# A change to a kernel

A Trainium2 kernel in Tile for eight cores. Each change is traced through the code before it is run; then its result is given, and at the end why.

## The inputs

From the reference program:

~~~python
kernel_name = 'mk_xattn_seq_d1_seqx_r4_4a12cb'
~~~

The reference program's inputs, by name, type and shape, before any split over the cores:

~~~text
x: bfloat16 [4, 512, 320]
ctx_2048: bfloat16 [4, 512, 512]
fside_Bx4x4_0: bfloat16 [4, 4, 4]
L0_xattn_w_q: bfloat16 [320, 320]
L0_xattn_w_k: bfloat16 [512, 320]
L0_xattn_w_v: bfloat16 [512, 320]
L0_xattn_w_k_ip: bfloat16 [512, 320]
L0_xattn_w_v_ip: bfloat16 [512, 320]
L0_xattn_w_out: bfloat16 [320, 320]
L0_xattn_b_out: bfloat16 [320]
~~~

## The kernel

This version passes the check below.

~~~python
from contextlib import ExitStack
import ml_dtypes
import numpy as np
import concourse.bass as bass
import concourse.tile as tile
from concourse import mybir
BF = mybir.dt.bfloat16
F32 = mybir.dt.float32
ALU = mybir.AluOpType
ACTF = mybir.ActivationFunctionType
SHIFT = 25.0
HEADS = (7, 7, 6)
H0 = (0, 7, 14)
ROWS = (112, 112, 96)
MASKV = 200.0
ORDER = ((0, 0), (1, 0), (0, 1), (0, 2), (1, 1), (1, 2))
C_ID, C_MM, C_SELK, C_END = 0, 128, 256, 264
F_GX, F_GY, F_SC, F_BOUND, F_TM, F_IM, F_BD, F_END = 0, 32, 64, 68, 69, 70, 71, 78
def input_shard_spec():
    ab = ("core_a", "core_b")
    return {
        "x": (ab, "hbm", None),
        "ctx_2048": (ab, None, None),
        "fside_Bx4x4_0": (ab, None, None),
    }
def bc(ap, dims):
    return bass.AP(tensor=ap.tensor, offset=ap.offset, ap=[list(ap.ap[0])] + [list(d) for d in dims])
def tables():
    a = np.zeros((128, C_END), np.float32)
    a[:, C_ID:C_ID + 128] = np.eye(128)
    a[0:4, C_MM + 112] = MASKV
    for m in range(4):
        a[m, C_MM + 113 + m] = -MASKV
        a[32, C_MM + 113 + m] = MASKV
    a[112, C_SELK:C_SELK + 4] = -MASKV
    for m in range(4):
        a[113 + m, C_SELK + 4 + m] = -MASKV
    f = np.zeros((128, F_END), np.float32)
    f[:, F_GX:F_GX + 32] = np.arange(32)
    f[:, F_GY:F_GY + 16] = np.arange(16)
    f[:, F_SC:F_SC + 4] = (31.0, 15.0, 31.0, 15.0)
    f[:, F_BOUND] = 3.0e38
    f[112, F_BOUND] = MASKV
    f[0:120, F_TM] = 1.0
    f[120:128, F_IM] = 1.0
    for h in range(7):
        f[16 * h:16 * h + 16, F_BD + h] = 1.0
        f[112:128, F_BD + h] = 1.0
    return a.astype(ml_dtypes.bfloat16), f
def kernel(tc, ins, outs):
    nc = tc.nc
    x, ctx, fs = ins["x"], ins["ctx_2048"], ins["fside_Bx4x4_0"]
    w_q, w_k, w_v = ins["L0_xattn_w_q"], ins["L0_xattn_w_k"], ins["L0_xattn_w_v"]
    w_ki, w_vi, w_o, b_o = (ins["L0_xattn_w_k_ip"], ins["L0_xattn_w_v_ip"], ins["L0_xattn_w_out"], ins["L0_xattn_b_out"])
    out = outs[0]
    ta, tf = tables()
    tab_a = nc.inline_tensor(ta, name="tab_a")
    tab_f = nc.inline_tensor(tf, name="tab_f")
    with ExitStack() as es:
        cp = es.enter_context(tc.sbuf_pool(name="const", bufs=1))
        ptp = es.enter_context(tc.sbuf_pool(name="probs", bufs=24))
        wp = es.enter_context(tc.sbuf_pool(name="work", bufs=3))
        ps_s = es.enter_context(tc.psum_pool(name="ps_s", bufs=2))
        ps_a = es.enter_context(tc.psum_pool(name="ps_a", bufs=2))
        ps_m = es.enter_context(tc.psum_pool(name="ps_m", bufs=2))
        E = mybir.EngineType
        es.enter_context(tc.manual_schedule(engines={E.PE, E.Activation, E.DVE, E.SP}))
        ca = cp.tile([128, C_END], BF, name="ca")
        cf = cp.tile([128, F_END], F32, name="cf")
        bb = cp.tile([8, 4], BF, name="bb")
        x_sb = cp.tile([128, 2, 320], BF, name="x_sb")
        wq_sb = [cp.tile([112, 2, 320], BF, name="wq_sb0"), cp.tile([96, 320], BF, name="wq_sb1")]
        cx = [cp.tile([128, 2, 512], BF, name=f"cx{i}") for i in range(2)]
        wk_sb = cp.tile([128, 4, 320], BF, name="wk_sb")
        wki_sb = cp.tile([128, 4, 320], BF, name="wki_sb")
        wv_sb = cp.tile([128, 4, 320], BF, name="wv_sb")
        wvi_sb = cp.tile([128, 4, 320], BF, name="wvi_sb")
        wo_sb = [cp.tile([112, 2, 320], BF, name="wo_sb0"), cp.tile([96, 320], BF, name="wo_sb1")]
        bias_sb = cp.tile([128, 320], BF, name="bias_sb")
        ld = nc.sync.dma_start
        cv = ctx[0].rearrange("(k p) n -> p k n", p=128)
        r128 = lambda w: w.rearrange("(k p) n -> p k n", p=128)
        nc.gpsimd.dma_start(out=bb[0:4, :], in_=fs[0])
        nc.scalar.dma_start(out=ca[:], in_=tab_a[:, :])
        nc.scalar.dma_start(out=cf[:], in_=tab_f[:, :])
        ld(out=x_sb[:], in_=x[0].rearrange("(k p) n -> p k n", p=128))
        ld(out=cx[0][:], in_=cv[:, 0:2, :])
        ld(out=wq_sb[0][:], in_=w_q[0:224, :].rearrange("(k p) n -> p k n", p=112))
        ld(out=wq_sb[1][:], in_=w_q[224:320, :])
        ld(out=wk_sb[:], in_=r128(w_k))
        ld(out=cx[1][:], in_=cv[:, 2:4, :])
        ld(out=wki_sb[:], in_=r128(w_ki))
        ld(out=wv_sb[:], in_=r128(w_v))
        ld(out=wvi_sb[:], in_=r128(w_vi))
        ld(out=wo_sb[0][:], in_=w_o[0:224, :].rearrange("(k p) n -> p k n", p=112))
        ld(out=wo_sb[1][:], in_=w_o[224:320, :])
        ld(out=bias_sb[:], in_=bass.AP(tensor=b_o[:].tensor, offset=0, ap=[[0, 128], [1, 320]]))
        pid = nc.gpsimd.partition_id()
        half = pid % 2
        wqk = lambda k, a, b: wq_sb[0][:, k, a:b] if k < 2 else wq_sb[1][:, a:b]
        wok = lambda k: wo_sb[0][:, k, :] if k < 2 else wo_sb[1][:, :]
        ident = ca[:, C_ID:C_ID + 128]
        wz = cp.tile([128, 512], BF, name="wz")
        nc.vector.memset(wz[:], 0.0)
        scr = cp.tile([128, 1], F32, name="scr")
        nc.scalar.activation(out=scr[:], in_=wz[:, 0:1], func=ACTF.Exp, bias=0.0, scale=1.0)
        def warm(n):
            w = ps_a.tile([128, 512], F32, name="warm", tag="a")
            for _ in range(n):
                nc.tensor.matmul(w[:], wz[:, 0:128], wz[:], start=True, stop=True)
        warm(6)
        inside = cp.tile([128, 256], BF, name="inside")
        nc.gpsimd.memset(inside[:], 0.0)
        nc.gpsimd.memset(inside[32:33, :], 1.0)
        bx = cp.tile([4, 4], F32, name="bx")
        ge = cp.tile([4, 64], F32, name="ge")
        le = cp.tile([4, 64], F32, name="le")
        grid = cf[0:4, F_GX:F_GX + 64].rearrange("p (a b) -> p a b", a=2)
        nc.vector.tensor_tensor(out=bx[:], in0=bb[0:4, :], in1=cf[0:4, F_SC:F_SC + 4], op=ALU.mult)
        for dst, lo, op in ((ge, 0, ALU.is_ge), (le, 2, ALU.is_le)):
            nc.vector.tensor_tensor(out=dst[:].rearrange("p (a b) -> p a b", a=2), in0=grid, in1=bc(bx[:, lo:lo + 2], [[1, 2], [0, 32]]), op=op)
        nc.vector.tensor_tensor(out=ge[:], in0=ge[:], in1=le[:], op=ALU.mult)
        gys = cp.tile([4, 8], F32, name="gys")
        nc.gpsimd.tensor_copy(out=gys[:], in_=ge[:, bass.ds(half * 8 + 32, 8)])
        nc.gpsimd.tensor_tensor(
            out=inside[0:4, :].rearrange("p (a b) -> p a b", a=8),
            in0=bc(gys[:], [[1, 8], [0, 32]]),
            in1=bc(ge[:, 0:32], [[0, 8], [1, 32]]), op=ALU.mult)
        bdf = cp.tile([128, 7, 128], BF, name="bdf")
        nc.gpsimd.tensor_copy(out=bdf[:], in_=bc(cf[:, F_BD:F_BD + 7], [[1, 7], [0, 128]]))
        KT = [[cp.tile([128, 256], BF, name=f"KT{c}{hf}") for hf in range(2)] for c in range(3)]
        for c in range(3):
            for hf in range(2):
                nc.gpsimd.memset(KT[c][hf][96:128, :], 0.0)
        for c in range(3):
            nc.gpsimd.tensor_copy(out=KT[c][1][96:128, 248:256], in_=ca[96:128, C_SELK:C_SELK + 8])
        Va = [cp.tile([128, 20, 17 if kb < 3 else 34], BF, name=f"Va{kb}") for kb in range(4)]
        for kb in range(3):
            nc.gpsimd.memset(Va[kb][:, :, 16:17], 1.0)
        nc.gpsimd.tensor_copy(out=Va[3][:, :, 16:17], in_=bc(cf[:, F_TM:F_TM + 1], [[0, 20], [0, 1]]))
        nc.gpsimd.tensor_copy(out=Va[3][:, :, 33:34], in_=bc(cf[:, F_IM:F_IM + 1], [[0, 20], [0, 1]]))
        tmask = cf[:, F_TM:F_TM + 1]
        imask = cf[:, F_IM:F_IM + 1]
        xT = [cp.tile([112, 2, 256], BF, name="xT0"), cp.tile([96, 256], BF, name="xT1")]
        pxt = ps_s.tile([128, 3, 256], BF, name="pxt", tag="s")
        for k in range(3):
            for qb in range(2):
                nc.tensor.transpose(pxt[0:ROWS[k], k, qb * 128:(qb + 1) * 128], x_sb[:, qb, 112 * k:112 * k + ROWS[k]], ident)
        nc.scalar.copy(out=xT[0][:], in_=pxt[0:112, 0:2, :])
        nc.vector.tensor_copy(out=xT[1][:], in_=pxt[0:96, 2, :])
        xTk = lambda k: xT[0][:, k, :] if k < 2 else xT[1][:]
        ctxT = [cp.tile([128, 4, 256], BF, name=f"ctxT{hf}") for hf in range(2)]
        def do_ctx(hf):
            for j in range(2):
                pt = ps_s.tile([128, 4, 128], BF, name="ptc", tag="s")
                for ct in range(4):
                    nc.tensor.transpose(pt[:, ct, :], cx[hf][:, j, ct * 128:(ct + 1) * 128], ident)
                eng = nc.vector.tensor_copy if j == 0 else nc.scalar.copy
                eng(out=ctxT[hf][:, :, j * 128:(j + 1) * 128], in_=pt[:])
        qbd = [[cp.tile([128, 7, 128], BF, name=f"qbd{c}{qb}") for qb in range(2)] for c in range(3)]
        qs = [cp.tile([128, 256], BF, name=f"qs{c}") for c in range(3)]
        def do_q(c):
            m, o = ROWS[c], 16 * H0[c]
            pq = ps_m.tile([128, 256], F32, name="pq", tag="m")
            nc.tensor.matmul(pq[:], ca[:, C_MM:C_MM + 128], inside[:], start=True, stop=False, skip_group_check=True)
            for k in range(3):
                nc.tensor.matmul(pq[0:m, :], wqk(k, o, o + m), xTk(k), start=False, stop=(k == 2), skip_group_check=True)
            nc.vector.tensor_scalar(out=qs[c][:], in0=pq[:], scalar1=cf[:, F_BOUND:F_BOUND + 1], scalar2=None, op0=ALU.min)
        def spread_q(c, qb):
            nh = HEADS[c]
            nc.vector.tensor_tensor(out=qbd[c][qb][:, 0:nh, :], in0=bc(qs[c][:, qb * 128:(qb + 1) * 128], [[0, nh], [1, 128]]), in1=bdf[:, 0:nh, :], op=ALU.mult)
        def do_k(c, hf, eng):
            m, o = ROWS[c], 16 * H0[c]
            n = 256 if hf == 0 else 248
            pk = ps_m.tile([112, 256], F32, name="pk", tag="m")
            for ct in range(4):
                nc.tensor.matmul(pk[0:m, 0:n], wk_sb[:, ct, o:o + m], ctxT[hf][:, ct, 0:n], start=(ct == 0), stop=(ct == 3))
            if hf == 1:
                for ct in range(4):
                    nc.tensor.matmul(pk[0:m, 248:256], wki_sb[:, ct, o:o + m], ctxT[1][:, ct, 248:256], start=(ct == 0), stop=(ct == 3))
            eng(out=KT[c][hf][0:m, :], in_=pk[0:m, :])
        def do_v(kb):
            pv = ps_m.tile([128, 320], F32, name="pv", tag="m")
            cT = ctxT[kb // 2][:, :, (kb % 2) * 128:(kb % 2) * 128 + 128]
            for ct in range(4):
                nc.tensor.matmul(pv[:], cT[:, ct, :], wv_sb[:, ct, :], start=(ct == 0), stop=(ct == 3))
            src = pv[:].rearrange("p (h d) -> p h d", d=16)
            if kb < 3:
                nc.vector.tensor_copy(out=Va[kb][:, :, 0:16], in_=src)
            else:
                nc.vector.tensor_scalar(out=Va[3][:, :, 0:16], in0=src, scalar1=tmask, scalar2=None, op0=ALU.mult)
        def do_vi():
            pvi = ps_m.tile([128, 320], F32, name="pvi", tag="m")
            for ct in range(4):
                nc.tensor.matmul(pvi[:], ctxT[1][:, ct, 128:256], wvi_sb[:, ct, :], start=(ct == 0), stop=(ct == 3))
            nc.vector.tensor_scalar(out=Va[3][:, :, 17:33], in0=pvi[:].rearrange("p (h d) -> p h d", d=16), scalar1=imask, scalar2=None, op0=ALU.mult)
        xb = cp.tile([128, 2, 320], F32, name="xb")
        for qb in range(2):
            nc.gpsimd.tensor_tensor(out=xb[:, qb, :], in0=x_sb[:, qb, :], in1=bias_sb[:], op=ALU.add)
        y = [cp.tile([128, 320], BF, name=f"y{qb}") for qb in range(2)]
        every = [cp.tile([128, 8, 320], BF, name=f"every{qb}") for qb in range(2)]
        aT = [[cp.tile([112, 128], BF, name=f"aT{qb}{c}") for c in range(3)] for qb in range(2)]
        probs = {}
        def scores(qb, c, kc):
            nh = HEADS[c]
            s = ps_s.tile([128, 1024], F32, name="s", tag="s")
            kt = KT[c][kc // 2][:, (kc % 2) * 128:(kc % 2) * 128 + 128]
            for (a, b) in ((0, 4), (4, nh)):
                nc.tensor.matmul(s[:, a * 128:b * 128], kt, qbd[c][qb][:, a:b, :].rearrange("p h q -> p (h q)"), start=True, stop=True)
            pt = ptp.tile([128, 896], BF, name="pt", tag="pt")
            nc.scalar.activation(out=pt[:, 0:nh * 128], in_=s[:, 0:nh * 128], func=ACTF.Exp, bias=-SHIFT, scale=0.25)
            probs[qb, c, kc] = pt
        accs = {}
        def pv(qb, c, kc, first=3, last=2):
            nh = HEADS[c]
            if kc == first:
                accs[qb, c] = ps_a.tile([128, 7, 34], F32, name="acc", tag="a")
            acc = accs[qb, c]
            w = 34 if kc == 3 else 17
            for h in range(nh):
                nc.tensor.matmul(acc[:, h, 0:w], probs[qb, c, kc][:, h * 128:(h + 1) * 128], Va[kc][:, H0[c] + h, :], start=(kc == first and h == 0), stop=(kc == last), skip_group_check=True)
        def norm(qb, c):
            nh, m = HEADS[c], ROWS[c]
            acc = accs[qb, c]
            rec = wp.tile([128, 7, 2], F32, name="rec", tag="rec")
            a4 = acc[:].rearrange("p h (t d) -> p h t d", t=2)
            nc.vector.reciprocal(out=rec[:, 0:nh, :], in_=a4[:, 0:nh, :, 16])
            tmp = wp.tile([128, 7, 2, 16], F32, name="tmp", tag="tmp")
            nc.vector.tensor_tensor(out=tmp[:, 0:nh], in0=a4[:, 0:nh, :, 0:16], in1=bc(rec[:, 0:nh, :], [[2, nh], [1, 2], [0, 16]]), op=ALU.mult)
            at = wp.tile([128, 112], BF, name="at", tag="at")
            nc.vector.tensor_tensor(out=at[:, 0:m].rearrange("p (h d) -> p h d", d=16), in0=tmp[:, 0:nh, 0, :], in1=tmp[:, 0:nh, 1, :], op=ALU.add)
            return at
        def trans(qb, c, at):
            m = ROWS[c]
            pat = ps_m.tile([112, 128], BF, name="pat", tag="m")
            nc.tensor.transpose(pat[0:m, :], at[:, 0:m], ident)
            nc.vector.tensor_copy(out=aT[qb][c][0:m, :], in_=pat[0:m, :])
        ats = {}
        def fin(qb, c):
            ats[qb, c] = norm(qb, c)
        def proj(qb, po, c):
            nc.tensor.matmul(po[:], aT[qb][c][0:ROWS[c], :], wok(c), start=(c == 0), stop=(c == 2))
        pos = {}
        def proj01(qb):
            pos[qb] = ps_m.tile([128, 320], F32, name="po", tag="m")
            proj(qb, pos[qb], 0)
            proj(qb, pos[qb], 1)
        warm(1)
        do_ctx(0)
        warm(1)
        do_q(0)
        spread_q(0, 0)
        warm(1)
        do_k(0, 0, nc.scalar.copy)
        spread_q(0, 1)
        do_q(1)
        do_q(2)
        tiles = []
        for i, (qb, c) in enumerate(ORDER):
            for kc in ((0, 1, 2, 3) if i == 0 else (3, 0, 1, 2)):
                tiles.append((qb, c, kc))
        def add_pv(qb, c):
            for kc in (3, 0, 1, 2):
                fill.append((0.2, (qb, c, kc), lambda qb=qb, c=c, kc=kc: pv(qb, c, kc)))
        vcopy = nc.vector.tensor_copy
        fill = []
        fill.append((0.45, None, lambda: do_k(1, 0, vcopy)))
        fill.append((0.5, None, lambda: do_k(1, 1, vcopy)))
        fill.append((0, None, lambda: spread_q(1, 0)))
        for kb in range(4):
            fill.append((0.53, None, lambda kb=kb: do_v(kb)))
        fill.append((0.53, None, do_vi))
        fill.append((0.45, None, lambda: do_k(2, 0, vcopy)))
        fill.append((0.5, None, lambda: do_k(2, 1, vcopy)))
        fill.append((0, None, lambda: spread_q(2, 0)))
        for j, (qb, c) in enumerate(ORDER):
            add_pv(qb, c)
            fill.append((0.0, (qb, c, 2), lambda qb=qb, c=c: fin(qb, c)))
            if j == 1:
                fill.append((0, None, lambda: spread_q(1, 1)))
            if j == 2:
                fill.append((0, None, lambda: spread_q(2, 1)))
            if j >= 1:
                pq_, pc_ = ORDER[j - 1]
                fill.append((0.1, None, lambda qb=pq_, c=pc_: trans(qb, c, ats[qb, c])))
            if j == 4:
                fill.append((0.4, None, lambda: (proj01(0), proj(0, pos[0], 2), emit_y(0))))
        def emit_y(qb):
            nc.vector.tensor_tensor(out=y[qb][:], in0=pos[qb][:], in1=xb[:, qb, :], op=ALU.add)
            cc.remote_dma_broadcast_einops(every[qb][:], y[qb][:], remote_sem=sems[qb], repeat="R p f -> S p R f")
        with tc.collective(replica_groups=[list(range(8))], shared_outs=[every[0][:], every[1][:]], sems=2) as cc:
            sems = cc.sems
            fi = 0
            for i, t in enumerate(tiles):
                scores(*t)
                if i == 0:
                    do_ctx(1)
                if i == 1:
                    do_k(0, 1, vcopy)
                done = tiles[:max(0, i - 1)]
                budget = 0.42
                while fi < len(fill) and budget > 0:
                    cost, need, fn = fill[fi]
                    if need is not None and need not in done:
                        break
                    fn()
                    budget -= cost
                    fi += 1
            while fi < len(fill):
                fill[fi][2]()
                fi += 1
                if fi == len(fill) - 1:
                    pass
            proj01(1)
            trans(1, 2, ats[1, 2])
            proj(1, pos[1], 2)
            emit_y(1)
            ov = out.rearrange("b (h k p) n -> k p (b h) n", h=2, k=2, p=128)
            for qb in range(2):
                cc.wait_inc(sems[qb], 16, acquire=[every[qb][:]])
                nc.sync.dma_start(out=ov[qb][:, 0:4], in_=every[qb][:, 0:4, :])
                nc.scalar.dma_start(out=ov[qb][:, 4:8], in_=every[qb][:, 4:8, :])
~~~

## The check

Each version is built for the chip and then run in the instruction-level simulator with its race detector on. The run must end, and the outputs must be finite and agree with the reference within bounds. A version can fail by a data race, a semaphore race, a deadlock, NaN or inf, wrong values, a read of memory that it has not written, or a refusal by the build. The simulator fills memory that was never written with NaN and refuses most reads of bytes that still belong to an earlier tile. Tile gives a tile its slot at its first write; tiles of one tag take their slots in the order in which the code first writes them, while other ready work may be reordered; a deadlock over slots is found when the kernel is built.

## Change 1, to the kernel above

~~~diff
--- before.py
+++ after.py
@@ -8,14 +8,15 @@
 F32 = mybir.dt.float32
 ALU = mybir.AluOpType
 ACTF = mybir.ActivationFunctionType
+ENG = mybir.EngineType
 SHIFT = 25.0
-HEADS = (7, 7, 6)
-H0 = (0, 7, 14)
-ROWS = (112, 112, 96)
 MASKV = 200.0
+COL0 = (0, 128, 192)
+RGS = ((0, 1, 2, 3), (0, 1, 2, 3), (2, 3))
+HEAD0 = (0, 8, 12)
 ORDER = ((0, 0), (1, 0), (0, 1), (0, 2), (1, 1), (1, 2))
-C_ID, C_MM, C_SELK, C_END = 0, 128, 256, 264
-F_GX, F_GY, F_SC, F_BOUND, F_TM, F_IM, F_BD, F_END = 0, 32, 64, 68, 69, 70, 71, 78
+C_ID, C_MM, C_SELK, C_HM, C_END = 0, 128, 256, 264, 266
+F_GX, F_GY, F_SC, F_BOUND, F_TM, F_IM, F_END = 0, 32, 64, 68, 69, 70, 71
 def input_shard_spec():
     ab = ("core_a", "core_b")
     return {
@@ -25,81 +26,84 @@
     }
 def bc(ap, dims):
     return bass.AP(tensor=ap.tensor, offset=ap.offset, ap=[list(ap.ap[0])] + [list(d) for d in dims])
-def tables():
+def table():
     a = np.zeros((128, C_END), np.float32)
     a[:, C_ID:C_ID + 128] = np.eye(128)
-    a[0:4, C_MM + 112] = MASKV
-    for m in range(4):
-        a[m, C_MM + 113 + m] = -MASKV
-        a[32, C_MM + 113 + m] = MASKV
-    a[112, C_SELK:C_SELK + 4] = -MASKV
-    for m in range(4):
-        a[113 + m, C_SELK + 4 + m] = -MASKV
+    for g in range(4):
+        a[0:4, C_MM + 32 * g] = MASKV
+        for m in range(4):
+            a[m, C_MM + 32 * g + 1 + m] = -MASKV
+            a[32, C_MM + 32 * g + 1 + m] = MASKV
+        a[32 * g, C_SELK:C_SELK + 4] = -MASKV
+        for m in range(4):
+            a[32 * g + 1 + m, C_SELK + 4 + m] = -MASKV
+        a[32 * g:32 * g + 16, C_HM] = 1.0
+        a[32 * g + 16:32 * g + 32, C_HM + 1] = 1.0
     f = np.zeros((128, F_END), np.float32)
     f[:, F_GX:F_GX + 32] = np.arange(32)
     f[:, F_GY:F_GY + 16] = np.arange(16)
     f[:, F_SC:F_SC + 4] = (31.0, 15.0, 31.0, 15.0)
     f[:, F_BOUND] = 3.0e38
-    f[112, F_BOUND] = MASKV
+    f[0::32, F_BOUND] = MASKV
     f[0:120, F_TM] = 1.0
     f[120:128, F_IM] = 1.0
-    for h in range(7):
-        f[16 * h:16 * h + 16, F_BD + h] = 1.0
-        f[112:128, F_BD + h] = 1.0
-    return a.astype(ml_dtypes.bfloat16), f
+    ab = a.astype(ml_dtypes.bfloat16)
+    return np.concatenate([ab, f.view(ml_dtypes.bfloat16)], axis=1)
 def kernel(tc, ins, outs):
     nc = tc.nc
     x, ctx, fs = ins["x"], ins["ctx_2048"], ins["fside_Bx4x4_0"]
     w_q, w_k, w_v = ins["L0_xattn_w_q"], ins["L0_xattn_w_k"], ins["L0_xattn_w_v"]
     w_ki, w_vi, w_o, b_o = (ins["L0_xattn_w_k_ip"], ins["L0_xattn_w_v_ip"], ins["L0_xattn_w_out"], ins["L0_xattn_b_out"])
     out = outs[0]
-    ta, tf = tables()
-    tab_a = nc.inline_tensor(ta, name="tab_a")
-    tab_f = nc.inline_tensor(tf, name="tab_f")
+    tab = nc.inline_tensor(table(), name="tab")
     with ExitStack() as es:
         cp = es.enter_context(tc.sbuf_pool(name="const", bufs=1))
-        ptp = es.enter_context(tc.sbuf_pool(name="probs", bufs=24))
+        ptp = es.enter_context(tc.sbuf_pool(name="probs", bufs=20))
         wp = es.enter_context(tc.sbuf_pool(name="work", bufs=3))
-        ps_s = es.enter_context(tc.psum_pool(name="ps_s", bufs=2))
-        ps_a = es.enter_context(tc.psum_pool(name="ps_a", bufs=2))
-        ps_m = es.enter_context(tc.psum_pool(name="ps_m", bufs=2))
-        E = mybir.EngineType
-        es.enter_context(tc.manual_schedule(engines={E.PE, E.Activation, E.DVE, E.SP}))
-        ca = cp.tile([128, C_END], BF, name="ca")
-        cf = cp.tile([128, F_END], F32, name="cf")
+        ps_s = es.enter_context(tc.psum_pool(name="ps_s", bufs=3))
+        ps_a = es.enter_context(tc.psum_pool(name="ps_a", bufs=1))
+        ps_m = es.enter_context(tc.psum_pool(name="ps_m", bufs=1))
+        es.enter_context(tc.manual_schedule(engines={ENG.PE, ENG.Activation, ENG.DVE, ENG.SP}))
+        ca = cp.tile([128, C_END + 2 * F_END], BF, name="ca")
         bb = cp.tile([8, 4], BF, name="bb")
         x_sb = cp.tile([128, 2, 320], BF, name="x_sb")
-        wq_sb = [cp.tile([112, 2, 320], BF, name="wq_sb0"), cp.tile([96, 320], BF, name="wq_sb1")]
+        wq_sb = cp.tile([128, 3, 320], BF, name="wq_sb")
         cx = [cp.tile([128, 2, 512], BF, name=f"cx{i}") for i in range(2)]
         wk_sb = cp.tile([128, 4, 320], BF, name="wk_sb")
         wki_sb = cp.tile([128, 4, 320], BF, name="wki_sb")
         wv_sb = cp.tile([128, 4, 320], BF, name="wv_sb")
         wvi_sb = cp.tile([128, 4, 320], BF, name="wvi_sb")
-        wo_sb = [cp.tile([112, 2, 320], BF, name="wo_sb0"), cp.tile([96, 320], BF, name="wo_sb1")]
-        bias_sb = cp.tile([128, 320], BF, name="bias_sb")
+        wo_sb = cp.tile([128, 3, 320], BF, name="wo_sb")
+        brow = cp.tile([128, 320], BF, name="brow")
+        orow = cp.tile([128, 128], BF, name="orow")
         ld = nc.sync.dma_start
         cv = ctx[0].rearrange("(k p) n -> p k n", p=128)
         r128 = lambda w: w.rearrange("(k p) n -> p k n", p=128)
-        nc.gpsimd.dma_start(out=bb[0:4, :], in_=fs[0])
-        nc.scalar.dma_start(out=ca[:], in_=tab_a[:, :])
-        nc.scalar.dma_start(out=cf[:], in_=tab_f[:, :])
+        nc.gpsimd.memset(wq_sb[0:64, 2, :], 0.0)
+        nc.gpsimd.memset(wo_sb[0:64, 2, :], 0.0)
+        nc.scalar.dma_start(out=ca[:], in_=tab[:, :])
+        nc.scalar.dma_start(out=bb[0:4, :], in_=fs[0])
         ld(out=x_sb[:], in_=x[0].rearrange("(k p) n -> p k n", p=128))
         ld(out=cx[0][:], in_=cv[:, 0:2, :])
-        ld(out=wq_sb[0][:], in_=w_q[0:224, :].rearrange("(k p) n -> p k n", p=112))
-        ld(out=wq_sb[1][:], in_=w_q[224:320, :])
+        ld(out=wq_sb[:, 0:2, :], in_=r128(w_q[0:256, :]))
+        ld(out=wq_sb[64:128, 2, :], in_=w_q[256:320, :])
         ld(out=wk_sb[:], in_=r128(w_k))
         ld(out=cx[1][:], in_=cv[:, 2:4, :])
         ld(out=wki_sb[:], in_=r128(w_ki))
         ld(out=wv_sb[:], in_=r128(w_v))
         ld(out=wvi_sb[:], in_=r128(w_vi))
-        ld(out=wo_sb[0][:], in_=w_o[0:224, :].rearrange("(k p) n -> p k n", p=112))
-        ld(out=wo_sb[1][:], in_=w_o[224:320, :])
-        ld(out=bias_sb[:], in_=bass.AP(tensor=b_o[:].tensor, offset=0, ap=[[0, 128], [1, 320]]))
-        pid = nc.gpsimd.partition_id()
+        ld(out=wo_sb[:, 0:2, :], in_=r128(w_o[0:256, :]))
+        ld(out=wo_sb[64:128, 2, :], in_=w_o[256:320, :])
+        nc.gpsimd.memset(brow[:], 0.0)
+        ld(out=brow[0:1, :], in_=b_o.rearrange("(o n) -> o n", o=1))
+        nc.gpsimd.memset(orow[:], 0.0)
+        nc.gpsimd.memset(orow[0:1, :], 1.0)
+        pid = nc.vector.partition_id()
         half = pid % 2
-        wqk = lambda k, a, b: wq_sb[0][:, k, a:b] if k < 2 else wq_sb[1][:, a:b]
-        wok = lambda k: wo_sb[0][:, k, :] if k < 2 else wo_sb[1][:, :]
         ident = ca[:, C_ID:C_ID + 128]
+        cf = ca[:, C_END:C_END + 2 * F_END].bitcast(F32)
+        tmask = cf[:, F_TM:F_TM + 1]
+        imask = cf[:, F_IM:F_IM + 1]
         wz = cp.tile([128, 512], BF, name="wz")
         nc.vector.memset(wz[:], 0.0)
         scr = cp.tile([128, 1], F32, name="scr")
@@ -116,204 +120,254 @@
         ge = cp.tile([4, 64], F32, name="ge")
         le = cp.tile([4, 64], F32, name="le")
         grid = cf[0:4, F_GX:F_GX + 64].rearrange("p (a b) -> p a b", a=2)
-        nc.vector.tensor_tensor(out=bx[:], in0=bb[0:4, :], in1=cf[0:4, F_SC:F_SC + 4], op=ALU.mult)
-        for dst, lo, op in ((ge, 0, ALU.is_ge), (le, 2, ALU.is_le)):
-            nc.vector.tensor_tensor(out=dst[:].rearrange("p (a b) -> p a b", a=2), in0=grid, in1=bc(bx[:, lo:lo + 2], [[1, 2], [0, 32]]), op=op)
-        nc.vector.tensor_tensor(out=ge[:], in0=ge[:], in1=le[:], op=ALU.mult)
-        gys = cp.tile([4, 8], F32, name="gys")
-        nc.gpsimd.tensor_copy(out=gys[:], in_=ge[:, bass.ds(half * 8 + 32, 8)])
-        nc.gpsimd.tensor_tensor(
-            out=inside[0:4, :].rearrange("p (a b) -> p a b", a=8),
-            in0=bc(gys[:], [[1, 8], [0, 32]]),
-            in1=bc(ge[:, 0:32], [[0, 8], [1, 32]]), op=ALU.mult)
-        bdf = cp.tile([128, 7, 128], BF, name="bdf")
-        nc.gpsimd.tensor_copy(out=bdf[:], in_=bc(cf[:, F_BD:F_BD + 7], [[1, 7], [0, 128]]))
-        KT = [[cp.tile([128, 256], BF, name=f"KT{c}{hf}") for hf in range(2)] for c in range(3)]
-        for c in range(3):
-            for hf in range(2):
-                nc.gpsimd.memset(KT[c][hf][96:128, :], 0.0)
-        for c in range(3):
-            nc.gpsimd.tensor_copy(out=KT[c][1][96:128, 248:256], in_=ca[96:128, C_SELK:C_SELK + 8])
+        def mask_chain():
+            nc.vector.tensor_tensor(out=bx[:], in0=bb[0:4, :], in1=cf[0:4, F_SC:F_SC + 4], op=ALU.mult)
+            for dst, lo, op in ((ge, 0, ALU.is_ge), (le, 2, ALU.is_le)):
+                nc.vector.tensor_tensor(out=dst[:].rearrange("p (a b) -> p a b", a=2), in0=grid, in1=bc(bx[:, lo:lo + 2], [[1, 2], [0, 32]]), op=op)
+            nc.vector.tensor_tensor(out=ge[:], in0=ge[:], in1=le[:], op=ALU.mult)
+            gys = ge[:, bass.ds(half * 8 + 32, 8)]
+            nc.vector.tensor_tensor(
+                out=inside[0:4, :].rearrange("p (a b) -> p a b", a=8),
+                in0=bc(gys, [[1, 8], [0, 32]]),
+                in1=bc(ge[:, 0:32], [[0, 8], [1, 32]]), op=ALU.mult)
+        selk = cp.tile([128, 128], BF, name="selk")
+        nc.gpsimd.memset(selk[:], 0.0)
+        nc.gpsimd.tensor_copy(out=selk[:, 120:128], in_=ca[:, C_SELK:C_SELK + 8])
         Va = [cp.tile([128, 20, 17 if kb < 3 else 34], BF, name=f"Va{kb}") for kb in range(4)]
         for kb in range(3):
             nc.gpsimd.memset(Va[kb][:, :, 16:17], 1.0)
-        nc.gpsimd.tensor_copy(out=Va[3][:, :, 16:17], in_=bc(cf[:, F_TM:F_TM + 1], [[0, 20], [0, 1]]))
-        nc.gpsimd.tensor_copy(out=Va[3][:, :, 33:34], in_=bc(cf[:, F_IM:F_IM + 1], [[0, 20], [0, 1]]))
-        tmask = cf[:, F_TM:F_TM + 1]
-        imask = cf[:, F_IM:F_IM + 1]
-        xT = [cp.tile([112, 2, 256], BF, name="xT0"), cp.tile([96, 256], BF, name="xT1")]
+        nc.gpsimd.tensor_copy(out=Va[3][:, :, 16:17], in_=bc(tmask, [[0, 20], [0, 1]]))
+        nc.gpsimd.tensor_copy(out=Va[3][:, :, 33:34], in_=bc(imask, [[0, 20], [0, 1]]))
+        at2 = [cp.tile([128, 2, 128], BF, name=f"at2{qb}") for qb in range(2)]
+        for qb in range(2):
+            nc.gpsimd.memset(at2[qb][:, :, 0:64], 0.0)
+        xT = cp.tile([128, 3, 256], BF, name="xT")
         pxt = ps_s.tile([128, 3, 256], BF, name="pxt", tag="s")
         for k in range(3):
             for qb in range(2):
-                nc.tensor.transpose(pxt[0:ROWS[k], k, qb * 128:(qb + 1) * 128], x_sb[:, qb, 112 * k:112 * k + ROWS[k]], ident)
-        nc.scalar.copy(out=xT[0][:], in_=pxt[0:112, 0:2, :])
-        nc.vector.tensor_copy(out=xT[1][:], in_=pxt[0:96, 2, :])
-        xTk = lambda k: xT[0][:, k, :] if k < 2 else xT[1][:]
+                nc.tensor.transpose(pxt[:, k, qb * 128:(qb + 1) * 128], x_sb[:, qb, COL0[k]:COL0[k] + 128], ident)
+        nc.vector.tensor_copy(out=xT[:, 0:2, :], in_=pxt[:, 0:2, :])
+        nc.scalar.copy(out=xT[:, 2, :], in_=pxt[:, 2, :])
         ctxT = [cp.tile([128, 4, 256], BF, name=f"ctxT{hf}") for hf in range(2)]
-        def do_ctx(hf):
-            for j in range(2):
-                pt = ps_s.tile([128, 4, 128], BF, name="ptc", tag="s")
-                for ct in range(4):
-                    nc.tensor.transpose(pt[:, ct, :], cx[hf][:, j, ct * 128:(ct + 1) * 128], ident)
-                eng = nc.vector.tensor_copy if j == 0 else nc.scalar.copy
-                eng(out=ctxT[hf][:, :, j * 128:(j + 1) * 128], in_=pt[:])
-        qbd = [[cp.tile([128, 7, 128], BF, name=f"qbd{c}{qb}") for qb in range(2)] for c in range(3)]
-        qs = [cp.tile([128, 256], BF, name=f"qs{c}") for c in range(3)]
-        def do_q(c):
-            m, o = ROWS[c], 16 * H0[c]
-            pq = ps_m.tile([128, 256], F32, name="pq", tag="m")
-            nc.tensor.matmul(pq[:], ca[:, C_MM:C_MM + 128], inside[:], start=True, stop=False, skip_group_check=True)
+        def do_ctx(hf, j, eng):
+            pt = ps_s.tile([128, 4, 128], BF, name="ptc", tag="s") if hf == 0 else ps_m.tile([128, 4, 128], BF, name="ptc", tag="m")
+            for ct in range(4):
+                nc.tensor.transpose(pt[:, ct, :], cx[hf][:, j, ct * 128:(ct + 1) * 128], ident)
+            eng(out=ctxT[hf][:, :, j * 128:(j + 1) * 128], in_=pt[:])
+        qbd = [[cp.tile([128, 2, 128], BF, name=f"qbd{c}{qb}") for qb in range(2)] for c in range(3)]
+        mq = [cp.tile([128, 2, 128], BF, name=f"mq{qb}") for qb in range(2)]
+        def do_q(c, ps):
+            pq = ps.tile([128, 256], F32, name="pq", tag="s" if ps is ps_s else "m")
             for k in range(3):
-                nc.tensor.matmul(pq[0:m, :], wqk(k, o, o + m), xTk(k), start=False, stop=(k == 2), skip_group_check=True)
-            nc.vector.tensor_scalar(out=qs[c][:], in0=pq[:], scalar1=cf[:, F_BOUND:F_BOUND + 1], scalar2=None, op0=ALU.min)
-        def spread_q(c, qb):
-            nh = HEADS[c]
-            nc.vector.tensor_tensor(out=qbd[c][qb][:, 0:nh, :], in0=bc(qs[c][:, qb * 128:(qb + 1) * 128], [[0, nh], [1, 128]]), in1=bdf[:, 0:nh, :], op=ALU.mult)
-        def do_k(c, hf, eng):
-            m, o = ROWS[c], 16 * H0[c]
+                nc.tensor.matmul(pq[:], wq_sb[:, k, COL0[c]:COL0[c] + 128], xT[:, k, :], start=(k == 0), stop=(k == 2))
+            for qb in range(2):
+                nc.vector.tensor_tensor(out=qbd[c][qb][:], in0=bc(pq[:, qb * 128:(qb + 1) * 128], [[0, 2], [1, 128]]),
+                                        in1=bc(ca[:, C_HM:C_HM + 2], [[1, 2], [0, 128]]), op=ALU.mult)
+        def do_mask():
+            pm = ps_m.tile([128, 256], F32, name="pm", tag="m")
+            nc.tensor.matmul(pm[:], ca[:, C_MM:C_MM + 128], inside[:], start=True, stop=True)
+            for qb in range(2):
+                nc.vector.tensor_scalar(out=mq[qb][:], in0=bc(pm[:, qb * 128:(qb + 1) * 128], [[0, 2], [1, 128]]),
+                                        scalar1=cf[:, F_BOUND:F_BOUND + 1], scalar2=None, op0=ALU.min)
+        KT = [[cp.tile([128, 256], BF, name=f"KT{c}{hf}") for hf in range(2)] for c in range(3)]
+        pks = {}
+        def k_part(c, hf, part, eng=None, ps=None):
+            o = COL0[c]
             n = 256 if hf == 0 else 248
-            pk = ps_m.tile([112, 256], F32, name="pk", tag="m")
-            for ct in range(4):
-                nc.tensor.matmul(pk[0:m, 0:n], wk_sb[:, ct, o:o + m], ctxT[hf][:, ct, 0:n], start=(ct == 0), stop=(ct == 3))
-            if hf == 1:
-                for ct in range(4):
-                    nc.tensor.matmul(pk[0:m, 248:256], wki_sb[:, ct, o:o + m], ctxT[1][:, ct, 248:256], start=(ct == 0), stop=(ct == 3))
-            eng(out=KT[c][hf][0:m, :], in_=pk[0:m, :])
-        def do_v(kb):
-            pv = ps_m.tile([128, 320], F32, name="pv", tag="m")
-            cT = ctxT[kb // 2][:, :, (kb % 2) * 128:(kb % 2) * 128 + 128]
-            for ct in range(4):
-                nc.tensor.matmul(pv[:], cT[:, ct, :], wv_sb[:, ct, :], start=(ct == 0), stop=(ct == 3))
+            ps = ps or ps_m
+            if part == 0:
+                pks[c, hf] = ps.tile([128, 256], F32, name="pk", tag="s" if ps is ps_s else "m")
+            pk = pks[c, hf]
+            for ct in (0, 1) if part == 0 else (2, 3):
+                nc.tensor.matmul(pk[:, 0:n], wk_sb[:, ct, o:o + 128], ctxT[hf][:, ct, 0:n], start=(ct == 0), stop=(ct == 3))
+            if part == 1:
+                if hf == 1:
+                    for ct in range(4):
+                        nc.tensor.matmul(pk[:, 248:256], wki_sb[:, ct, o:o + 128], ctxT[1][:, ct, 248:256], start=(ct == 0), stop=(ct == 3))
+                eng(out=KT[c][hf][:], in_=pk[:])
+        pvs = {}
+        def v_part(kb, part):
+            if part == 0:
+                pvs[kb] = ps_m.tile([128, 320], F32, name="pv", tag="m")
+            pv = pvs[kb]
+            w = wv_sb if kb < 4 else wvi_sb
+            k = min(kb, 3)
+            cT = ctxT[k // 2][:, :, (k % 2) * 128:(k % 2) * 128 + 128]
+            for ct in (0, 1) if part == 0 else (2, 3):
+                nc.tensor.matmul(pv[:], cT[:, ct, :], w[:, ct, :], start=(ct == 0), stop=(ct == 3))
+            if part == 0:
+                return
             src = pv[:].rearrange("p (h d) -> p h d", d=16)
             if kb < 3:
                 nc.vector.tensor_copy(out=Va[kb][:, :, 0:16], in_=src)
+            elif kb == 3:
+                nc.vector.tensor_scalar(out=Va[3][:, :, 0:16], in0=src, scalar1=tmask, scalar2=None, op0=ALU.mult)
             else:
-                nc.vector.tensor_scalar(out=Va[3][:, :, 0:16], in0=src, scalar1=tmask, scalar2=None, op0=ALU.mult)
-        def do_vi():
-            pvi = ps_m.tile([128, 320], F32, name="pvi", tag="m")
-            for ct in range(4):
-                nc.tensor.matmul(pvi[:], ctxT[1][:, ct, 128:256], wvi_sb[:, ct, :], start=(ct == 0), stop=(ct == 3))
-            nc.vector.tensor_scalar(out=Va[3][:, :, 17:33], in0=pvi[:].rearrange("p (h d) -> p h d", d=16), scalar1=imask, scalar2=None, op0=ALU.mult)
-        xb = cp.tile([128, 2, 320], F32, name="xb")
-        for qb in range(2):
-            nc.gpsimd.tensor_tensor(out=xb[:, qb, :], in0=x_sb[:, qb, :], in1=bias_sb[:], op=ALU.add)
+                nc.vector.tensor_scalar(out=Va[3][:, :, 17:33], in0=src, scalar1=imask, scalar2=None, op0=ALU.mult)
         y = [cp.tile([128, 320], BF, name=f"y{qb}") for qb in range(2)]
         every = [cp.tile([128, 8, 320], BF, name=f"every{qb}") for qb in range(2)]
-        aT = [[cp.tile([112, 128], BF, name=f"aT{qb}{c}") for c in range(3)] for qb in range(2)]
+        aT = [[cp.tile([128, 128], BF, name=f"aT{qb}{c}") for c in range(3)] for qb in range(2)]
         probs = {}
-        def scores(qb, c, kc):
-            nh = HEADS[c]
-            s = ps_s.tile([128, 1024], F32, name="s", tag="s")
-            kt = KT[c][kc // 2][:, (kc % 2) * 128:(kc % 2) * 128 + 128]
-            for (a, b) in ((0, 4), (4, nh)):
-                nc.tensor.matmul(s[:, a * 128:b * 128], kt, qbd[c][qb][:, a:b, :].rearrange("p h q -> p (h q)"), start=True, stop=True)
-            pt = ptp.tile([128, 896], BF, name="pt", tag="pt")
-            nc.scalar.activation(out=pt[:, 0:nh * 128], in_=s[:, 0:nh * 128], func=ACTF.Exp, bias=-SHIFT, scale=0.25)
-            probs[qb, c, kc] = pt
+        def score_mms(t):
+            qb, c, rgp, kp = t
+            s = ps_s.tile([128, 2, 2, 256], F32, name="s", tag="s")
+            ops = []
+            for k in range(2):
+                kc = 2 * kp + k
+                for i, rg in enumerate(rgp):
+                    r = slice(32 * rg, 32 * rg + 32)
+                    ops.append((s[:, i, k, :], KT[c][kp][r, k * 128:k * 128 + 128], qbd[c][qb][r, :, :], True, kc != 3))
+            if kp == 1:
+                for i, rg in enumerate(rgp):
+                    r = slice(32 * rg, 32 * rg + 32)
+                    ops.append((s[:, i, 1, :], selk[r, :], mq[qb][r, :, :], False, True))
+            return s, ops
+        def scores(ts):
+            made = [score_mms(t) for t in ts]
+            n = max(len(m[1]) for m in made)
+            for j in range(0, n, 2):
+                for _, ops in made:
+                    for (o, l, r, st, sp) in ops[j:j + 2]:
+                        nc.tensor.matmul(o, l, r.rearrange("p h q -> p (h q)"), start=st, stop=sp, skip_group_check=True)
+            for t, (s, _) in zip(ts, made):
+                pt = ptp.tile([128, 1024], BF, name="pt", tag="pt")
+                nc.scalar.activation(out=pt[:], in_=s[:].rearrange("p a b c -> p (a b c)"), func=ACTF.Exp, bias=-SHIFT, scale=0.25)
+                probs[t] = pt
         accs = {}
-        def pv(qb, c, kc, first=3, last=2):
-            nh = HEADS[c]
-            if kc == first:
-                accs[qb, c] = ps_a.tile([128, 7, 34], F32, name="acc", tag="a")
+        def pv(t, first, last):
+            qb, c, rgp, kp = t
+            if first:
+                accs[qb, c] = ps_a.tile([128, 8, 34], F32, name="acc", tag="a")
             acc = accs[qb, c]
-            w = 34 if kc == 3 else 17
-            for h in range(nh):
-                nc.tensor.matmul(acc[:, h, 0:w], probs[qb, c, kc][:, h * 128:(h + 1) * 128], Va[kc][:, H0[c] + h, :], start=(kc == first and h == 0), stop=(kc == last), skip_group_check=True)
+            n = 0
+            for i, rg in enumerate(rgp):
+                for j in range(2):
+                    slot = 2 * (rg - RGS[c][0]) + j
+                    h = HEAD0[c] + 2 * rg + j
+                    for k in range(2):
+                        kc = 2 * kp + k
+                        w = 34 if kc == 3 else 17
+                        o = (i * 4 + k * 2 + j) * 128
+                        nc.tensor.matmul(acc[:, slot, 0:w], probs[t][:, o:o + 128], Va[kc][:, h, :], start=(first and n == 0), stop=(last and n == 7), skip_group_check=True)
+                        n += 1
+        ats = {}
         def norm(qb, c):
-            nh, m = HEADS[c], ROWS[c]
             acc = accs[qb, c]
-            rec = wp.tile([128, 7, 2], F32, name="rec", tag="rec")
+            nh = 2 * len(RGS[c])
             a4 = acc[:].rearrange("p h (t d) -> p h t d", t=2)
-            nc.vector.reciprocal(out=rec[:, 0:nh, :], in_=a4[:, 0:nh, :, 16])
-            tmp = wp.tile([128, 7, 2, 16], F32, name="tmp", tag="tmp")
-            nc.vector.tensor_tensor(out=tmp[:, 0:nh], in0=a4[:, 0:nh, :, 0:16], in1=bc(rec[:, 0:nh, :], [[2, nh], [1, 2], [0, 16]]), op=ALU.mult)
-            at = wp.tile([128, 112], BF, name="at", tag="at")
-            nc.vector.tensor_tensor(out=at[:, 0:m].rearrange("p (h d) -> p h d", d=16), in0=tmp[:, 0:nh, 0, :], in1=tmp[:, 0:nh, 1, :], op=ALU.add)
-            return at
-        def trans(qb, c, at):
-            m = ROWS[c]
-            pat = ps_m.tile([112, 128], BF, name="pat", tag="m")
-            nc.tensor.transpose(pat[0:m, :], at[:, 0:m], ident)
-            nc.vector.tensor_copy(out=aT[qb][c][0:m, :], in_=pat[0:m, :])
-        ats = {}
-        def fin(qb, c):
-            ats[qb, c] = norm(qb, c)
-        def proj(qb, po, c):
-            nc.tensor.matmul(po[:], aT[qb][c][0:ROWS[c], :], wok(c), start=(c == 0), stop=(c == 2))
+            at = at2[qb] if c == 2 else wp.tile([128, 2, 128], BF, name="at", tag="at")
+            o = 64 if c == 2 else 0
+            nc.vector.tensor_tensor(out=at[:, :, o:128].rearrange("p t (h d) -> p h t d", d=16), in0=a4[:, 0:nh, :, 0:16],
+                                    in1=bc(a4[:, 0:nh, :, 16:17], [[34, nh], [17, 2], [0, 16]]), op=ALU.divide)
+            ats[qb, c] = at
+        def trans(qb, c):
+            pat = ps_m.tile([128, 128], F32, name="pat", tag="m")
+            for t in range(2):
+                nc.tensor.matmul(pat[:], ats[qb, c][:, t, :], ident, start=(t == 0), stop=(t == 1))
+            nc.vector.tensor_copy(out=aT[qb][c][:], in_=pat[:])
         pos = {}
-        def proj01(qb):
-            pos[qb] = ps_m.tile([128, 320], F32, name="po", tag="m")
-            proj(qb, pos[qb], 0)
-            proj(qb, pos[qb], 1)
+        def resid(qb, ps, tag):
+            pos[qb] = ps.tile([128, 320], F32, name="po", tag=tag)
+            nc.tensor.matmul(pos[qb][:], ident, x_sb[:, qb, :], start=True, stop=False)
+            nc.tensor.matmul(pos[qb][:], orow[:], brow[:], start=False, stop=False)
+        def proj(qb, c):
+            nc.tensor.matmul(pos[qb][:], aT[qb][c][:], wo_sb[:, c, :], start=False, stop=(c == 2))
+        def emit_y(qb):
+            if qb == 0:
+                nc.vector.tensor_copy(out=y[qb][:], in_=pos[qb][:])
+            else:
+                nc.vector.tensor_copy(out=y[qb][:, 0:160], in_=pos[qb][:, 0:160])
+                nc.scalar.copy(out=y[qb][:, 160:320], in_=pos[qb][:, 160:320])
+            cc.remote_dma_broadcast_einops(every[qb][:], y[qb][:], remote_sem=sems[qb], repeat="R p f -> S p R f")
+        vcopy, acopy = nc.vector.tensor_copy, nc.scalar.copy
+        mask_chain()
         warm(1)
-        do_ctx(0)
+        do_ctx(0, 0, vcopy)
+        do_ctx(0, 1, acopy)
         warm(1)
-        do_q(0)
-        spread_q(0, 0)
+        do_q(0, ps_s)
+        do_mask()
         warm(1)
-        do_k(0, 0, nc.scalar.copy)
-        spread_q(0, 1)
-        do_q(1)
-        do_q(2)
-        tiles = []
-        for i, (qb, c) in enumerate(ORDER):
-            for kc in ((0, 1, 2, 3) if i == 0 else (3, 0, 1, 2)):
-                tiles.append((qb, c, kc))
-        def add_pv(qb, c):
-            for kc in (3, 0, 1, 2):
-                fill.append((0.2, (qb, c, kc), lambda qb=qb, c=c, kc=kc: pv(qb, c, kc)))
-        vcopy = nc.vector.tensor_copy
+        k_part(0, 0, 0, ps=ps_s)
+        k_part(0, 0, 1, acopy)
+        pairs = []
+        for (qb, c) in ORDER:
+            if c < 2:
+                pairs += [[(qb, c, (0, 1), 0), (qb, c, (2, 3), 0)], [(qb, c, (0, 1), 1), (qb, c, (2, 3), 1)]]
+            else:
+                pairs += [[(qb, c, (2, 3), 0), (qb, c, (2, 3), 1)]]
+        tiles = [t for p in pairs for t in p]
+        idx = {t: i for i, t in enumerate(tiles)}
         fill = []
-        fill.append((0.45, None, lambda: do_k(1, 0, vcopy)))
-        fill.append((0.5, None, lambda: do_k(1, 1, vcopy)))
-        fill.append((0, None, lambda: spread_q(1, 0)))
-        for kb in range(4):
-            fill.append((0.53, None, lambda kb=kb: do_v(kb)))
-        fill.append((0.53, None, do_vi))
-        fill.append((0.45, None, lambda: do_k(2, 0, vcopy)))
-        fill.append((0.5, None, lambda: do_k(2, 1, vcopy)))
-        fill.append((0, None, lambda: spread_q(2, 0)))
+        add = lambda cost, need, dead, fn: fill.append((cost, need, dead, fn))
+        add(0.3, None, 1, lambda: do_ctx(1, 0, vcopy))
+        add(0.3, None, 1, lambda: do_ctx(1, 1, vcopy))
+        add(0.27, None, 1, lambda: k_part(0, 1, 0))
+        add(0.37, None, 1, lambda: k_part(0, 1, 1, vcopy))
+        add(0.4, None, 3, lambda: do_q(1, ps_m))
+        add(0.27, None, 4, lambda: k_part(1, 0, 0))
+        add(0.27, None, 4, lambda: k_part(1, 0, 1, vcopy))
+        add(0.27, None, 5, lambda: k_part(1, 1, 0))
+        add(0.37, None, 5, lambda: k_part(1, 1, 1, vcopy))
+        for kb in (0, 1):
+            add(0.33, None, None, lambda kb=kb: v_part(kb, 0))
+            add(0.33, None, None, lambda kb=kb: v_part(kb, 1))
+        later = []
+        for kb in (2, 3, 4):
+            later.append((0.33, None, None, lambda kb=kb: v_part(kb, 0)))
+            later.append((0.33, None, None, lambda kb=kb: v_part(kb, 1)))
+        later.append((0.4, None, 5, lambda: do_q(2, ps_m)))
+        later.append((0.27, None, 6, lambda: k_part(2, 0, 0)))
+        later.append((0.27, None, 6, lambda: k_part(2, 0, 1, vcopy)))
+        later.append((0.27, None, 6, lambda: k_part(2, 1, 0)))
+        later.append((0.37, None, 6, lambda: k_part(2, 1, 1, vcopy)))
+        prev = None
         for j, (qb, c) in enumerate(ORDER):
-            add_pv(qb, c)
-            fill.append((0.0, (qb, c, 2), lambda qb=qb, c=c: fin(qb, c)))
-            if j == 1:
-                fill.append((0, None, lambda: spread_q(1, 1)))
-            if j == 2:
-                fill.append((0, None, lambda: spread_q(2, 1)))
-            if j >= 1:
-                pq_, pc_ = ORDER[j - 1]
-                fill.append((0.1, None, lambda qb=pq_, c=pc_: trans(qb, c, ats[qb, c])))
+            ts = [t for t in tiles if t[0] == qb and t[1] == c]
+            for i, t in enumerate(ts):
+                if j == 0 and i == 2:
+                    fill += later[0:6]
+                if j == 1 and i == 0:
+                    fill += later[6:]
+                add(0.22, idx[t], None, lambda t=t, i=i, n=len(ts): pv(t, i == 0, i == n - 1))
+                if prev is not None and i == len(ts) - 1:
+                    add(0.14, None, None, lambda a=prev: trans(*a))
+            add(0.0, None, None, lambda qb=qb, c=c: norm(qb, c))
+            prev = (qb, c)
             if j == 4:
-                fill.append((0.4, None, lambda: (proj01(0), proj(0, pos[0], 2), emit_y(0))))
-        def emit_y(qb):
-            nc.vector.tensor_tensor(out=y[qb][:], in0=pos[qb][:], in1=xb[:, qb, :], op=ALU.add)
-            cc.remote_dma_broadcast_einops(every[qb][:], y[qb][:], remote_sem=sems[qb], repeat="R p f -> S p R f")
+                def fin0():
+                    resid(0, ps_m, "m")
+                    for c in range(3):
+                        proj(0, c)
+                    emit_y(0)
+                add(0.8, None, None, fin0)
         with tc.collective(replica_groups=[list(range(8))], shared_outs=[every[0][:], every[1][:]], sems=2) as cc:
             sems = cc.sems
             fi = 0
-            for i, t in enumerate(tiles):
-                scores(*t)
-                if i == 0:
-                    do_ctx(1)
-                if i == 1:
-                    do_k(0, 1, vcopy)
-                done = tiles[:max(0, i - 1)]
-                budget = 0.42
-                while fi < len(fill) and budget > 0:
-                    cost, need, fn = fill[fi]
-                    if need is not None and need not in done:
+            for p, ts in enumerate(pairs):
+                while fi < len(fill) and any(d is not None and d <= p for _, _, d, _ in fill[fi:]):
+                    fill[fi][3]()
+                    fi += 1
+                scores(ts)
+                budget = 1.2
+                spent = 0.0
+                while fi < len(fill) and spent < budget:
+                    cost, need, _, fn = fill[fi]
+                    if need is not None and need > (2 * p - 2 if spent < 0.6 else 2 * p - 1):
                         break
                     fn()
-                    budget -= cost
+                    spent += cost
                     fi += 1
             while fi < len(fill):
-                fill[fi][2]()
+                if fi == len(fill) - 2:
+                    pass
+                fill[fi][3]()
                 fi += 1
-                if fi == len(fill) - 1:
-                    pass
-            proj01(1)
-            trans(1, 2, ats[1, 2])
-            proj(1, pos[1], 2)
+            resid(1, ps_s, "s")
+            proj(1, 0)
+            proj(1, 1)
+            trans(1, 2)
+            proj(1, 2)
             emit_y(1)
             ov = out.rearrange("b (h k p) n -> k p (b h) n", h=2, k=2, p=128)
             for qb in range(2):
~~~

### Trace

1. Hunks in order.
 - Constants: heads regrouped 8/8/4 through `COL0`, `RGS`, `HEAD0`; `C_HM` added, `F_BD` dropped.
 - `table()`: mask rows repeated at every 32g; both tables joined into one bf16 array.
 - Pools: probs 20, `ps_s` 3, `ps_a` 1, `ps_m` 1.
 - Loads: `wq_sb`/`wo_sb` as [128,3,320] with zeroed halves; `brow`, `orow`; `bb` moves to the scalar queue; `partition_id` moves to VectorE.
 - `cf` becomes a bitcast view of `ca`; `mask_chain` runs on VectorE.
 - `selk`, `at2`, `xT`, `do_ctx`, `do_q`, `do_mask`, `k_part`, `v_part` rewritten.
 - `score_mms`/`scores`: 32-row tiles. `pv`: eight head slots. `norm`: one divide. `trans`, `resid`, `proj`, `emit_y` rewritten.
 - Fill gains deadlines; score tiles are issued in pairs.

2. PSUM space. `s` is `[128, 2, 2, 256]` F32, 4096 B, two banks; three slots make 6. Tag "a" is at most 2048 B (`warm`), and `acc` is 8·34·4 = 1088 B: 1 bank. Tag "m" peaks at 320·4 = 1280 B: 1 bank. The total is exactly 8 banks.

3. Do row tiles collide in a bank? In `s[:, i, k, :]`, index i selects a 2048 B bank and is tied to one `rg`. Pair 0 uses groups (0,1) in one tile and (2,3) in another, so four groups use four banks. Pair 6 is c=2: both tiles use groups 2 and 3, again with one group per bank. The Trainium skill's PSUM page forbids different row tiles in one bank at once; one `rg` per bank closes that.

4. Accumulation bits in scores. With kp=1, bank i receives k=0 with start, then k=1 with start, then `selk` without start on k=1 columns. The second start clears the bank's bits but leaves k=0 data, which receives nothing more. The k=1 columns have their bits set again, so `selk` adds. Interleaving by `ops[j:j + 2]` keeps this order: j=0, 2, 4.

5. Mask meaning. `inside` rows 0:4 hold the boxes and row 32 holds ones. Row 32g of `pm` is 200·count, capped at 200 by `f[0::32, F_BOUND]`; row 32g+1+m is 200−200·inside. `selk` columns 120:128 are keys 504..511, matching the old columns 248:256 of the second half. Each group has its own copy, so the sum over 32 rows counts it once.

6. Is the bitcast usable through `bc`? `C_END` 266 begins at byte 532, a multiple of 4. `bc(tmask, ...)` copies tensor and offset; an AP's dtype is carried by its tensor handle, so an F32 view should survive. `gys` goes through `bc` with a runtime offset, carried only if `ap.offset` holds the expression; the printed lines do not settle that, and the finding does not rest on it.

7. Head indices. c=2 uses columns 192:320 and groups 2,3: h = 12+4..12+7 = 16..19, slots 0..3. `at2` columns 0:64 are zeroed, 64:128 are written. `wo_sb[64:128, 2]` holds rows 256:320, and the lower half is zeroed. `wq_sb` k=2 likewise multiplies columns 192:256 of x by zero, so nothing is counted twice. `brow` and `orow` are zeroed before row 0 is filled.

8. Schedule. Pairs: (0,0) is p=0,1; (1,0) p=2,3; (0,1) p=4,5; (0,2) p=6; (1,1) p=7,8; (1,2) p=9. At p=1 deadline 1 forces the second context half and `KT[0][1]`. Group 1 is forced by p=3..5 and first used at p=4, with kp=1 at p=5. Group 2 is forced by 6. `pv` needs at most tile 2p−1 while 2p+1 has been issued. `v_part` 2..4 precedes the kp=1 `pv` of the first group. Deadline-forced items ahead of group 2 are `pv` calls of already issued tiles.

9. Slots. Score tiles number 4·4+2·2 = 20, equal to the probs buffers. Tag "a" has one slot, and each `norm` is queued before the next group's first `pv`. Tag "m" parts 0 and 1 are adjacent in fill, with only scores able to fall between. `fin0` comes after `trans(0, 2)`, which runs at j=4. No slot cycle appears.

10. `pv` bits: the first tile is kp=0, with start on its first matmul only; other columns find clear bits and overwrite. At kc=3 the width is 34, so columns 17:34 overwrite and 0:17 add. Every column read by `norm` is written.

11. Operands of `norm`. The removed code took `reciprocal` into the SBUF tile `rec`, then multiplied PSUM by SBUF. The new line is `in0=a4[:, 0:nh, :, 0:16], in1=bc(a4[:, 0:nh, :, 16:17], ...)`, `op=ALU.divide`. `a4` is a view of `acc`, and `acc` comes from `ps_a`, a `psum_pool`. Are both tensor inputs in PSUM? Yes: `bc` only rebuilds the steps on the same tensor, and `in1` is a full tensor operand, not a pointer scalar. The Trainium skill's PSUM page states that a VectorE instruction may take at most one tensor input from PSUM, and that a second is read as zeros. A chip would divide by zero here. Every one of the six `norm` calls has this form.

12. Among the other new VectorE operands: `do_q` takes PSUM with SBUF `ca`; `do_mask` takes PSUM and an SBUF scalar; the `emit_y` copies have one input, and its two engines' reads of one bank are the same tile, ordered by Tile. None repeats the fault.

13. Weighing. Scheduling, slots, bits and indices close. The double PSUM input in `norm` breaks an operand rule on every path. The build meets it first if it checks operand memories. The forecast is a refusal by the build, with moderate confidence.

Verdict before the run: the build refuses it (chance of passing: 36 in 100).

### Result

The version was refused by the build.

~~~text
AssertionError: tensor_tensor: in0 and in1 cannot both be in PSUM; an instruction reads at most one non-scalar input from PSUM (copy one to SBUF first)
~~~

## Trying a fix

Step 11 found this fault: in0 and in1 of the message's tensor_tensor are the two `a4` views in `norm`, both on `acc` from `ps_a`. The denominators must reach SBUF first; a reciprocal into `rec` supplies that. No other printed VectorE line pairs two PSUM tensors.

~~~diff
--- before.py
+++ after.py
@@ -258,6 +258,8 @@
             at = at2[qb] if c == 2 else wp.tile([128, 2, 128], BF, name="at", tag="at")
             o = 64 if c == 2 else 0
+            rec = wp.tile([128, 8, 2], F32, name="rec", tag="rec")
+            nc.vector.reciprocal(out=rec[:, 0:nh, :], in_=a4[:, 0:nh, :, 16])
             nc.vector.tensor_tensor(out=at[:, :, o:128].rearrange("p t (h d) -> p h t d", d=16), in0=a4[:, 0:nh, :, 0:16],
-                                    in1=bc(a4[:, 0:nh, :, 16:17], [[34, nh], [17, 2], [0, 16]]), op=ALU.divide)
+                                    in1=bc(rec[:, 0:nh, :], [[2, nh], [1, 2], [0, 16]]), op=ALU.mult)
             ats[qb, c] = at
         def trans(qb, c):
~~~

The multiply now reads `a4` from PSUM and `rec` from SBUF, and the reciprocal has one input. `rec` holds 16 F32 values, 64 bytes a partition, in three buffers, and each is used up within its own `norm`, so no slot cycle arises. PSUM stays at eight banks. What the refusal may have hidden is the runtime offset through `bc` in `mask_chain`, or an ordering fault in the new schedule; neither looks likely. Chance of passing: 80 in 100.

The patched version passed the check.

The pass confirms that the refusal is gone and that nothing it hid in the lines that the patch keeps fails this check, the runtime offset through `bc` in `mask_chain` included; the patched version was not run on a chip. The patch cures the fault, since the second tensor input really lies in SBUF. It gives up the single divide in `norm`.

## Why change 1 failed

The rule that decides is the operand limit that the Trainium skill's PSUM page gives for VectorE: at most one tensor input from PSUM. Pointer scalars do not count, but the broadcast denominator is a full tensor operand. Before the change, the kernel kept to the limit by dividing in two steps, with the reciprocal stored in SBUF in between; folding the two into one instruction lost that protection.

On a chip. The build refuses this version, so no program exists and nothing reaches a chip.

The trace in hindsight. The forecast was right. Step 11 decided it: it followed `a4` to `acc` and `ps_a` and saw that `bc` keeps the tensor.

Step 8 is false in "at p=1 deadline 1 forces the second context half and `KT[0][1]`". After `scores` at p=0 the loop runs fills while `spent < budget`, with 1.2. The first four entries cost 0.3, 0.3, 0.27 and 0.37 and have no `need`; 0.87 is spent before the fourth, so all four run at p=0, and the deadline has nothing left to force. Their order before the second pair stands. The same holds for group 1, whose five entries all run from the budget at p=1 and p=2, before any deadline forces them. In group 2 only `do_q(2)` is forced, at p=5; its four `k_part` calls run from the budget after the scores of p=5. The step is also incomplete in "Deadline-forced items ahead of group 2 are `pv` calls": `norm(0, 0)` is forced there too, after the last two `pv` calls of its group, so the order is still sound.

Step 6 left open whether `ap.offset` carries the runtime offset of `gys`; the patched version keeps that line and passes, so the check accepts it. Step 13's doubt, build or simulator, is settled by the assertion.

To carry over. For each VectorE instruction with two tensor inputs that a change adds or rewrites, trace each input through its views and broadcasts back to its pool: at most one non-scalar input may come from PSUM.
